# A change to a kernel

A Trainium2 kernel in raw Bass. Each change is traced through the code before it is run; then its result is given, and at the end why.

## The inputs

The reference program's inputs, by name, type and shape:

~~~text
x: float32 [16, 512, 256]
adj: float32 [512, 512]
L0_gnn_Wq: float32 [256, 256]
L0_gnn_Wk: float32 [256, 256]
L0_gnn_Wv: float32 [256, 256]
L1_gnn_weight: float32 [256, 256]
L1_gnn_bias: float32 [256]
L2_gnn_w3_w: float32 [256, 512]
L2_gnn_w3_b: float32 [256]
L2_gnn_u3_w: float32 [256, 256]
L2_gnn_u3_b: float32 [256]
L2_gnn_w4_w: float32 [256, 512]
L2_gnn_w4_b: float32 [256]
L2_gnn_w5_w: float32 [256, 512]
L2_gnn_w5_b: float32 [256]
L2_gnn_u5_w: float32 [256, 256]
L2_gnn_u5_b: float32 [256]
L3_gnn_Wq: float32 [256, 256]
L3_gnn_bq: float32 [256]
L3_gnn_Wk: float32 [256, 256]
L3_gnn_bk: float32 [256]
L3_gnn_Wv: float32 [256, 256]
L3_gnn_bv: float32 [256]
L3_gnn_Wo: float32 [256, 256]
L3_gnn_bo: float32 [256]
~~~

## The kernel

This version passes the check below. Parts that the changes do not touch are left out, as marked.

~~~python
import numpy as np
from contextlib import ExitStack
import concourse.bass as bass
from concourse import mybir
F32 = mybir.dt.float32
F32R = mybir.dt.float32r
ALU = mybir.AluOpType
ACT = mybir.ActivationFunctionType
AX = mybir.AxisListType
P = 128
LANES = 2
STEPS = 3
HEADS = 8
EPS = 1e-5
NEG = 1.0e9
def gnn_stack(nc, x, adj, wq0, wk0, wv0, w1, b1, w3, bw3, u3, bu3, w4, bw4, w5, bw5, u5, bu5,
              wq, bq, wk, bk, wv, bv, wo, bo, out):
    B, N, D = x.shape
    NT = N // P
    DT = D // P
    ITERS = B // LANES
    HD = D // HEADS
    PAIRS = HEADS // 2
# ... lines 24 to 29 stand in the diff
    with ExitStack() as ctx:
        def sb(name, shape, dt=F32):
            return ctx.enter_context(nc.sbuf_tensor(name, shape, dt))
        def sem(name):
            return ctx.enter_context(nc.semaphore(name))
        def sems(name, n=LANES):
            return [sem(f"{name}{k}") for k in range(n)]
# ... lines 37 to 40 left out
        W = {n: sb(f"W_{n}", [P, 2, DT, D], F32R) for n in wnames}
        Wo = sb("W_o", [P, 2, PAIRS, D], F32R)
        ident = sb("ident", [P, P])
        ones1 = sb("ones1", [P, 1])
        b1row = sb("b1row", [P, D])
        crow = sb("crow", [P, D])
        cols = sb("cols", [P, 10, DT])
        BW3, BU3, BW4, BW5, BU5, BQ, BK, BZ, BR, BH = range(10)
        bv4 = sb("bv4", [P, PAIRS])
        dinv = sb("dinv", [P, NT])
        dtmp = sb("dtmp", [P, 3, NT])
        mhalf = sb("mhalf", [P, 8])
        xn = sb("xn", [P, LANES, NT, D])
        stats = sb("stats", [P, LANES, NT, 6])
        mv = sb("mv", [P, LANES, NT, 2])
        veps = sb("veps", [P, LANES, NT])
        rstd = sb("rstd", [P, LANES, NT])
# ... lines 58 to 67 stand in the diff
        def rview(unit, a, b, units=1):
            return ra[:, unit * UNIT:(unit + units) * UNIT].rearrange("p (s a b) -> p s a b", a=a, b=b)
        def f32(v):
            return v.bitcast(F32)
        H, L = 0, 1
        XNS = [rview(0, NT, D), rview(1, NT, D)]
        HTS = [rview(2, DT, N), rview(3, DT, N)]
        AB = [rview(4, DT, N), rview(5, DT, N)]
        RELH = [ra[:, (2 + l) * UNIT:(3 + l) * UNIT].rearrange("p (a b) -> p a b", a=NT) for l in range(2)]
        RELL = [ra[:, (4 + l) * UNIT:(5 + l) * UNIT].rearrange("p (a b) -> p a b", a=NT) for l in range(2)]
        STK = rview(0, 2, N, units=2)
        SRC = [rview(2, 4, N, units=2), rview(4, 4, N, units=2)]
        VP = ra[:, 6 * UNIT:8 * UNIT].rearrange("p (a e c) -> p a e c", e=2, c=P)
        X3T = rview(8, DT, N)
        PT = rview(9, 2, N, units=2)
        REL = [fview(0, NT, N), fview(NT * N, NT, N)]
# ... lines 84 to 90 stand in the diff
        def natural(b):
# ... lines 92 to 98 stand in the diff
        y_ps = sems("y_ps"); y_h = sems("y_h"); y_l = sems("y_l")
        s_ps = sems("gram_ps"); rel_f = sems("rel_masked"); rel_h = sems("rel_h"); rel_l = sems("rel_l")
        sq_f = sems("rel_squared"); sq_s = sems("squares_summed"); ssq_ps = sems("ssq_ps")
        ssq_c = sems("ssq_copied"); rn_r = sems("rnorm_ready")
        u_ps = sems("u_ps"); u_h = sems("u_h"); u_l = sems("u_l"); o_ps = sems("o_ps")
# ... lines 104 to 110 stand in the diff
        tp_ps = sems("hn_ps")
        a_ps = sem("a_ps"); a_h = sem("a_h"); a_l = sem("a_l")
        r_ps = sem("r_ps"); r_t = sem("r_tanh"); z_ps = sem("z_ps"); z_t = sem("z_tanh")
        v_ps = sem("hv_ps"); v_t = sem("hv_tanh"); rh_l = sem("rh_l")
        x3_r = sems("x3_ready"); x3_ps = sems("x3T_ps"); x3_h = sems("x3T_h"); x3_l = sems("x3T_l")
        q_ps = sems("q_ps"); k_ps = sems("k_ps"); vv_ps = sems("v_ps")
        q_h = sems("q_h"); k_h = sems("k_h"); vv_h = sems("v_h")
        q_l = sems("q_l"); k_l = sems("k_l"); vv_l = sems("v_l")
        stk = sems("stacked", 4)
        sc_ps = sem("score_ps"); ttr = sem("score_masked"); ex = sem("score_exp"); nrm = sem("prob_ready")
        rs_r = sem("row_sum_inverted")
        pt_ps = sem("probT_ps"); pt_h = sem("probT_h"); pt_l = sem("probT_l"); pv = sem("pv_done")
# ... lines 123 to 129 stand in the diff
            eng.sem_inc(gates[who], 1)
        block = ctx.enter_context(nc.Block())
        st3, st4, st5 = [fview(k * DT * 2 * D, DT, 2 * D) for k in range(3)]
# ... lines 133 to 138 left out
        def _(sp):
# ... lines 140 to 160 left out
            for l in range(LANES):
                sp.sem_inc(out_done[l], 16)
            with sp.Fori(0, ITERS) as it:
                for n in range(HEADJOBS):
                    l, h, slot = n // HEADS, n % HEADS, n % 4
                    if h == 0:
# ... lines 167 to 176 stand in the diff
                    for k, parts in ((0, (0, 0, 1, 1)), (1, (2, 3, 2, 3))):
                        for c, part in enumerate(parts):
                            sp.dma_start(f32(STK[c * HD:(c + 1) * HD, slot, k, :]),
                                         f32(SRC[l][r:r + HD, g, part, :])).then_inc(stk[slot], 16)
                    if n == HEADS + 6:
                        sp.wait_ge(x4_r[0], it + 1)
# ... lines 183 to 190 left out
        def _(gp):
# ... lines 192 to 200 left out
            with gp.Fori(0, ITERS) as it:
                done = [0]
                def link(ins):
                    done[0] += 1
                    ins.then_inc(c_pool, 1)
                    gp.wait_ge(c_pool, it * PCHAIN + done[0])
                def rstd_of(l, k):
# ... lines 208 to 213 stand in the diff
                    gp.dma_start(xn[:, l, :, :], xv[l][it]).then_inc(x_in[l], 16)
                    gp.wait_ge(x_in[l], it * 16 + 16)
                    settle(gp, "pool")
# ... lines 217 to 261 stand in the diff
        @block.scalar
        def _(act):
            def copy(dst, src):
                return nc.scalar.copy(dst, src)
            act.wait_ge(q_prep, 12)
            copy(W["w1"][:, H], st1).then_inc(q_act, 1)
# ... lines 268 to 271 left out
            for k, name in enumerate(["wv0", "w4", "wd", "w5", "u3", "u5", "g0"]):
                act.wait_ge(q_pe, k + 1)
                copy(W[name][:, H], ps[:, k, :].rearrange("p (a b) -> p a b", a=DT)).then_inc(q_act, 1)
            for t in range(NT):
                act.wait_ge(q_pe, 9 + t)
                copy(adjT[:, H, t], ps[:, t, :]).then_inc(q_act, 1)
            act.sem_inc(z_t, 1)
# ... lines 279 to 325 stand in the diff
                                                       bias=cols[:, BZ, d:d + 1], scale=0.5)
                        ins.then_inc(z_t, 1)
                        act.wait_ge(v_ps, m)
                        for d in range(DT):
# ... lines 330 to 339 stand in the diff
                        ins = nc.scalar.activation(SRC[l][:, d, 2 * k], ps[:, b + d], ACT.Identity,
                                                   bias=cols[:, bias, d:d + 1])
                    ins.then_inc(sem_h[l], 1)
                def v_hi(l, b):
                    act.wait_ge(vv_ps[l], v)
# ... lines 345 to 376 stand in the diff
        def _(dve):
            TT, STT, TS = nc.vector.tensor_tensor, nc.vector.scalar_tensor_tensor, nc.vector.tensor_scalar
# ... lines 379 to 430 left out
            with dve.Fori(0, ITERS) as it:
                v = it + 1
                done = [0]
                def link(ins):
                    done[0] += 1
                    ins.then_inc(c_dve, 1)
                    dve.wait_ge(c_dve, it * CHAIN + done[0])
# ... lines 438 to 444 stand in the diff
                    settle(dve, "dve")
                    for t in range(NT):
# ... lines 447 to 454 stand in the diff
                                     ALU.subtract, ALU.mult)
                        link(ins)
# ... lines 457 to 468 stand in the diff
                        TT(REL[l][:, t], pair(4 * l + 2 * c), adj_n[:, t], ALU.mult).then_inc(rel_f[l], 1)
                    for c in range(2):
                        t = slice(2 * c, 2 * c + 2)
# ... lines 472 to 537 stand in the diff
                        ins = STT(SRC[l][:, d, 2 * k + L], ps[:, b + d], cols[:, bias, d:d + 1],
                                  f32(SRC[l][:, d, 2 * k]), ALU.add, ALU.subtract)
                    ins.then_inc(sem_l[l], 1)
                def v_lo(l, b):
                    dve.wait_ge(vv_h[l], v)
                    src = natural(b).rearrange("p t (j e c) -> p (t j) e c", e=2, c=HD)
# ... lines 544 to 569 stand in the diff
                                scalar=3.0e38, op0=ALU.add, op1=ALU.min, accum_out=nmax[:, g:g + 1]
                            ).then_inc(ttr, 1)
                    def prob_lo(q):
                        if 0 <= n < HEADJOBS:
# ... lines 574 to 583 stand in the diff
                        pr = n // 2 - 1
                        tile, k = (pr % PAIRS) // 2, 2 * (pr % 2)
                        lo(SRC[pr // PAIRS][:, tile, k + L], ps[:, 2 + pr % 2], SRC[pr // PAIRS][:, tile, k + H],
# ... lines 587 to 594 stand in the diff
            mm = nc.tensor.matmul
            def mm3(dst, w_h, w_l, m_h, m_l, first, last, again=False):
# ... lines 597 to 599 left out
            def through(b, w, src, first=True, last=True, again=False):
                for o in range(DT):
                    c = slice(o * P, (o + 1) * P)
                    for d in range(DT):
                        ins = mm3(ps[:, b + o, :], w[:, H, d, c], w[:, L, d, c], src[:, H, d], src[:, L, d],
                                  first and d == 0, last and d == DT - 1, again)
                return ins
# ... lines 607 to 613 left out
            def to_natural(b, src, w):
                dst = natural(b)
                for t in range(NT):
                    c = slice(t * P, (t + 1) * P)
                    for d in range(DT):
                        ins = mm3(dst[:, t], src[:, H, d, c], src[:, L, d, c], w[:, H, d], w[:, L, d],
                                  d == 0, d == DT - 1)
                return ins
            def transpose_nodes(b, src):
                for d in range(DT):
                    for t in range(NT):
                        ins = nc.tensor.transpose(ps[:, b + d, t * P:(t + 1) * P], src[:, t, d * P:(d + 1) * P],
                                                  ident[:, :])
                return ins
            def transpose_features(b, src):
                dst = natural(b)
                for t in range(NT):
                    for d in range(DT):
                        ins = nc.tensor.transpose(dst[:, t, d * P:(d + 1) * P], src[:, d, t * P:(t + 1) * P],
                                                  ident[:, :])
                return ins
# ... lines 635 to 651 left out
            for t in range(NT):
                for s in range(NT):
                    ins = nc.tensor.transpose(ps[:, t, s * P:(s + 1) * P], adj_n[:, s, t * P:(t + 1) * P],
                                              ident[:, :])
                ins.then_inc(q_pe, 1)
# ... lines 657 to 669 stand in the diff
                        for d in range(DT):
# ... lines 671 to 681 stand in the diff
                    for t in range(NT):
# ... lines 683 to 770 stand in the diff
                    if n == HEADS or n == HEADJOBS:
                        l = n // HEADS - 1
                        pe.wait_ge(ot_l, it * (HEADJOBS // 2) + n // 2)
                        dst = natural(2)
# ... lines 775 to 795 left out
    args.append(nc.dram_tensor("out_0", shape, F32, kind="ExternalOutput").ap())
# ... lines 797 to 799 left out
~~~

## The check

Each version is built for the chip and then run in the instruction-level simulator with its race detector on. The run must end, and the outputs must be finite and agree with the reference within bounds. A version can fail by a data race, a semaphore race, a deadlock, NaN or inf, wrong values, a read of memory that it has not written, or a refusal by the build. The simulator fills memory that was never written with NaN and refuses most reads of bytes that still belong to an earlier tile.

## Change 1, to the kernel above

~~~diff
--- before.py
+++ after.py
@@ -24,6 +24,7 @@
     HEADJOBS = LANES * HEADS
     QT = NT * HEADJOBS
     UNIT = 2 * DT * N
+    RING = 3 * NT
     assert NT * D == DT * N and HD == 32 and N == 512 and D == 256
     xv = x.rearrange("(i l) (t p) d -> l i p t d", l=LANES, p=P)
     ov = out.rearrange("(i l) (t p) d -> l i p t d", l=LANES, p=P)
@@ -58,10 +59,10 @@
         rsd = sb("rsd", [P, LANES, NT])
         ssq = sb("ssq", [P, LANES, NT])
         rnorm = sb("rnorm", [P, LANES, NT])
-        nmax = sb("nmax", [P, 8])
-        esum = sb("esum", [P, 8])
-        rsum = sb("rsum", [P, 8])
-        fa = sb("fa", [P, 5 * DT * N])
+        nmax = sb("nmax", [P, RING])
+        esum = sb("esum", [P, RING])
+        rsum = sb("rsum", [P, RING])
+        fa = sb("fa", [P, RING * N])
         ra = sb("ra", [P, 11 * UNIT], F32R)
         def fview(word, a, b):
             return fa[:, word:word + a * b].rearrange("p (a b) -> p a b", a=a)
@@ -84,7 +85,7 @@
         XS = [fview(0, NT, D), fview(NT * N, NT, D)]
         hT = [fview(0, DT, N), fview(DT * N, DT, N)]
         tr, tz, thv = [fview((2 + k) * DT * N, DT, N) for k in range(3)]
-        SC = fview(0, 8, N)
+        SC = fview(0, RING, N)
         ps = ctx.enter_context(nc.psum_tensor("ps", [P, 8, N], F32))
         def pair(b):
             return ps[:, b:b + 2, :]
@@ -92,7 +93,7 @@
             return ps[:, b:b + 2, :].rearrange("p b (t d) -> p (b t) d", d=D)
         q_w = sem("setup_loads"); q_adj = sem("setup_adj_load"); q_prep = sem("setup_dve")
         q_act = sem("setup_act"); q_pe = sem("setup_pe"); q_pool = sem("setup_pool")
-        c_dve = sem("dve_chain"); c_dve2 = sem("dve_chain_l2"); c_pool = sem("pool_chain")
+        c_dve = sem("dve_chain"); c_pool = sem("pool_chain")
         x_in = sems("x_loaded"); out_done = sems("out_stored")
         xT_ps = sems("xT_ps"); xT_h = sems("xT_h"); xT_l = sems("xT_l")
         xs_l = sems("x_split")
@@ -104,7 +105,7 @@
         ln_v = sems("ln_var"); ln_r = sems("ln_rstd")
         x1s_f = sems("x1_scaled"); x1s_h = sems("x1s_h"); x1s_l = sems("x1s_l"); xb_r = sems("x1_plus_bias")
         t_ps = sems("t_ps"); t_h = sems("t_h"); t_l = sems("t_l"); o1_ps = sems("o1_ps")
-        x2_r = sems("x2_ready"); x2_h = sems("x2_h")
+        x2_r = sems("x2_ready")
         hT_ps = sems("hT_ps"); hT_h = sems("hT_h")
         h_f = sems("h_ready"); hT_l = sems("hT_l")
         xn_h = sems("hn_h"); xn_l = sems("hn_l")
@@ -123,7 +124,7 @@
         ot_h = sem("ot_h"); ot_l = sem("ot_l")
         yo_ps = sems("attn_out_ps"); yo_r = sems("attn_out_read"); xc_r = sems("x3_plus_const")
         x4_r = sems("x4_ready")
-        CHAIN, CHAIN2, PCHAIN = 28, 8, 2
+        CHAIN, PCHAIN = 50, 2
         Q_PREP_ALL, Q_PE_ALL = 40, 12
         gates = {"dve": sem("dve_gate"), "pool": sem("pool_gate"), "sp": sem("sp_gate")}
         def settle(eng, who):
@@ -167,10 +168,6 @@
                         sp.wait_ge(q_l[l], it + 1)
                         sp.wait_ge(k_l[l], it + 1)
                         settle(sp, "sp")
-                    if n == 0:
-                        for m in range(LANES):
-                            sp.wait_ge(x3_r[m], it + 1)
-                        settle(sp, "sp")
                     if n >= 4:
                         sp.wait_ge(sc_ps, it * QT + (n - 3) * NT)
                     g, r = h // 4, (h % 4) * HD
@@ -208,6 +205,21 @@
                     gp.wait_ge(ln_v[l], it * 4 + (k + 1))
                     nc.gpsimd.tensor_tensor(rstd[:, l, :], veps[:, l, :], mhalf[:, 0:NT],
                                             ALU.pow).then_inc(ln_r[l], 1)
+                def squares(l):
+                    gp.wait_ge(sq_f[l], it + 1)
+                    for t in range(1, NT):
+                        nc.gpsimd.tensor_tensor(REL[l][:, 0], REL[l][:, 0], REL[l][:, t],
+                                                ALU.add).then_inc(sq_s[l], 1)
+                        if t < NT - 1:
+                            gp.wait_ge(sq_s[l], it * (NT - 1) + t)
+                def rnorm_of(l):
+                    gp.wait_ge(ssq_c[l], it + 1)
+                    nc.gpsimd.tensor_tensor(rnorm[:, l, :], ssq[:, l, :], mhalf[:, 0:NT],
+                                            ALU.pow).then_inc(rn_r[l], 1)
+                def add_row(l, row, signal):
+                    for t in range(NT):
+                        ins = nc.gpsimd.tensor_tensor(xn[:, l, t], xn[:, l, t], row[:, :], ALU.add)
+                    ins.then_inc(signal[l], 1)
                 for l in range(LANES):
                     gp.wait_ge(out_done[l], it * 16 + 16)
                     settle(gp, "pool")
@@ -217,45 +229,34 @@
                     link(nc.gpsimd.tensor_scalar(XNS[l][:, H], xn[:, l], 1.0, 1.0, ALU.mult, ALU.mult))
                     nc.gpsimd.tensor_tensor(XNS[l][:, L], xn[:, l], f32(XNS[l][:, H]),
                                             ALU.subtract).then_inc(xs_l[l], 1)
-                for l in range(LANES):
-                    gp.wait_ge(sq_f[l], it + 1)
-                    for t in range(1, NT):
-                        ins = nc.gpsimd.tensor_tensor(REL[l][:, 0], REL[l][:, 0], REL[l][:, t], ALU.add)
-                        if t < NT - 1:
-                            ins.then_inc(sq_s[l], 1)
-                            gp.wait_ge(sq_s[l], it * (NT - 1) + t)
-                        else:
-                            ins.then_inc(sq_s[l], 1)
-                for l in range(LANES):
-                    gp.wait_ge(ssq_c[l], it + 1)
-                    nc.gpsimd.tensor_tensor(rnorm[:, l, :], ssq[:, l, :], mhalf[:, 0:NT],
-                                            ALU.pow).then_inc(rn_r[l], 1)
-                    rstd_of(l, 0)
-                for l in range(LANES):
-                    gp.wait_ge(x1s_f[l], it + 1)
-                    for t in range(NT):
-                        ins = nc.gpsimd.tensor_tensor(xn[:, l, t], xn[:, l, t], b1row[:, :], ALU.add)
-                    ins.then_inc(xb_r[l], 1)
-                for l in range(LANES):
-                    rstd_of(l, 1)
-                for l in range(LANES):
-                    rstd_of(l, 2)
+                squares(0)
+                rnorm_of(0)
+                rstd_of(0, 0)
+                squares(1)
+                rnorm_of(1)
+                gp.wait_ge(x1s_f[0], it + 1)
+                add_row(0, b1row, xb_r)
+                rstd_of(1, 0)
+                gp.wait_ge(x1s_f[1], it + 1)
+                add_row(1, b1row, xb_r)
+                rstd_of(0, 1)
+                rstd_of(1, 1)
+                rstd_of(0, 2)
+                rstd_of(1, 2)
                 for l in range(LANES):
                     gp.wait_ge(x3_ps[l], it + 1)
-                    for t in range(NT):
-                        ins = nc.gpsimd.tensor_tensor(xn[:, l, t], xn[:, l, t], crow[:, :], ALU.add)
-                    ins.then_inc(xc_r[l], 1)
+                    add_row(l, crow, xc_r)
                 for n in range(HEADJOBS):
                     gp.wait_ge(ex, it * QT + (n + 1) * NT)
-                    s0 = (n % 2) * NT
+                    s0 = (n % 3) * NT
                     nc.gpsimd.tensor_tensor(rsum[:, s0:s0 + NT], esum[:, s0:s0 + NT], mhalf[:, 4:4 + NT],
-                                                  ALU.pow).then_inc(rs_r, 1)
+                                            ALU.pow).then_inc(rs_r, 1)
                     gp.wait_ge(rs_r, it * HEADJOBS + (n + 1))
                     settle(gp, "pool")
                     for t in range(NT):
                         nc.gpsimd.tensor_scalar(SC[:, s0 + t], SC[:, s0 + t], rsum[:, s0 + t:s0 + t + 1], 1.0,
                                                 ALU.mult, ALU.mult).then_inc(nrm, 1)
-                    if n == HEADS + 2:
+                    if n == HEADS + 3:
                         rstd_of(0, 3)
                 rstd_of(1, 3)
                 assert done[0] == PCHAIN
@@ -279,47 +280,47 @@
             act.sem_inc(v_t, 1)
             with act.Fori(0, ITERS) as it:
                 v = it + 1
-                for l in range(LANES):
-                    act.wait_ge(xT_ps[l], v)
-                    copy(HTS[l][:, H], pair(4 * l)).then_inc(xT_h[l], 1)
-                for l in range(LANES):
-                    act.wait_ge(y_ps[l], v)
-                    copy(AB[l][:, H], pair(4 * l + 2)).then_inc(y_h[l], 1)
-                for l in range(LANES):
+                def hi(dst, src, ready, signal, value=None):
+                    act.wait_ge(ready, v if value is None else value)
+                    copy(dst, src).then_inc(signal, 1)
+                def rel_hi(l):
                     for c in range(2):
-                        act.wait_ge(rel_f[l], it * 2 + (c + 1))
-                        copy(RELH[l][:, 2 * c:2 * c + 2], REL[l][:, 2 * c:2 * c + 2]).then_inc(rel_h[l], 1)
-                for l in range(LANES):
+                        t = slice(2 * c, 2 * c + 2)
+                        hi(RELH[l][:, t], REL[l][:, t], rel_f[l], rel_h[l], it * 2 + (c + 1))
+                def square(l):
                     act.wait_ge(rel_l[l], v)
                     nc.scalar.activation(REL[l][:, :, :], REL[l][:, :, :], ACT.Square).then_inc(sq_f[l], 1)
-                for l in range(LANES):
-                    act.wait_ge(u_ps[l], v)
-                    copy(AB[l][:, H], pair(4 * l)).then_inc(u_h[l], 1)
-                for l in range(LANES):
-                    act.wait_ge(x1s_f[l], v)
-                    copy(XNS[l][:, H], XS[l]).then_inc(x1s_h[l], 1)
-                for l in range(LANES):
-                    act.wait_ge(t_ps[l], v)
-                    copy(AB[l][:, H], pair(4 * l)).then_inc(t_h[l], 1)
-                for l in range(LANES):
-                    if l == 0:
-                        act.wait_ge(x2_r[0], v)
-                        copy(XNS[0][:, H], xn[:, 0]).then_inc(xn_h[0], 1)
-                    act.wait_ge(hT_ps[l], v)
-                    copy(HTS[l][:, H], pair(4 * l)).then_inc(hT_h[l], 1)
-                with act.Fori(0, STEPS) as j:
+                hi(HTS[0][:, H], pair(0), xT_ps[0], xT_h[0])
+                hi(AB[0][:, H], pair(2), y_ps[0], y_h[0])
+                rel_hi(0)
+                hi(HTS[1][:, H], pair(4), xT_ps[1], xT_h[1])
+                hi(AB[1][:, H], pair(6), y_ps[1], y_h[1])
+                square(0)
+                hi(AB[0][:, H], pair(0), u_ps[0], u_h[0])
+                rel_hi(1)
+                square(1)
+                hi(AB[1][:, H], pair(4), u_ps[1], u_h[1])
+                hi(XNS[0][:, H], XS[0], x1s_f[0], x1s_h[0])
+                hi(AB[0][:, H], pair(0), t_ps[0], t_h[0])
+                hi(XNS[1][:, H], XS[1], x1s_f[1], x1s_h[1])
+                hi(AB[1][:, H], pair(4), t_ps[1], t_h[1])
+                hi(XNS[0][:, H], xn[:, 0], x2_r[0], xn_h[0])
+                hi(HTS[0][:, H], pair(0), hT_ps[0], hT_h[0])
+                for j in range(STEPS):
                     for l in range(LANES):
-                        m = it * 6 + j * 2 + (l + 1)
+                        m = it * 6 + (j * 2 + l + 1)
                         o = 1 - l
-                        act.wait_ge(a_ps, m)
-                        copy(AB[0][:, H], pair(0)).then_inc(a_h, 1)
+                        hi(AB[0][:, H], pair(0), a_ps, a_h, m)
                         act.wait_ge(r_ps, m)
                         for d in range(DT):
                             ins = nc.scalar.activation(tr[:, d], ps[:, 2 + d], ACT.Tanh,
                                                        bias=cols[:, BR, d:d + 1], scale=0.5)
                         ins.then_inc(r_t, 1)
-                        act.wait_ge(tp_ps[o], it * (3 + o) + j + 1)
-                        copy(XNS[o][:, H], natural(6)).then_inc(xn_h[o], 1)
+                        if l == 0 and j == 0:
+                            hi(XNS[1][:, H], xn[:, 1], x2_r[1], xn_h[1], v)
+                            hi(HTS[1][:, H], pair(6), hT_ps[1], hT_h[1], it * 3 + 1)
+                        elif not (l == 1 and j == STEPS - 1):
+                            hi(XNS[o][:, H], natural(6), tp_ps[o], xn_h[o], it * 3 + (j + l))
                         act.wait_ge(z_ps, m)
                         for d in range(DT):
                             ins = nc.scalar.activation(tz[:, d], ps[:, 2 + d], ACT.Tanh,
@@ -330,10 +331,8 @@
                             ins = nc.scalar.activation(thv[:, d], ps[:, 4 + d], ACT.Tanh,
                                                        bias=cols[:, BH, d:d + 1])
                         ins.then_inc(v_t, 1)
-                        act.wait_ge(h_f[l], it * 4 + j + 2)
-                        copy(HTS[l][:, H], hT[l]).then_inc(hT_h[l], 1)
-                act.wait_ge(tp_ps[1], it * 4 + 4)
-                copy(XNS[1][:, H], natural(6)).then_inc(xn_h[1], 1)
+                        if j < STEPS - 1:
+                            hi(HTS[l][:, H], hT[l], h_f[l], hT_h[l], it * 4 + (j + 2))
                 def proj_hi(sem_ps, sem_h, l, b, k, bias):
                     act.wait_ge(sem_ps[l], v)
                     for d in range(DT):
@@ -345,32 +344,40 @@
                     src = natural(b).rearrange("p t (j e c) -> p (t j) e c", e=2, c=HD)
                     copy(VP[:, :, 0, 0:HD], src[:, :, 0])
                     copy(VP[:, :, 1, 2 * HD:3 * HD], src[:, :, 1]).then_inc(vv_h[l], 1)
-                for l in range(LANES):
-                    act.wait_ge(x3_ps[l], v)
-                    if l == 1:
-                        act.wait_ge(vv_ps[0], v)
-                    copy(X3T[:, H], pair(4)).then_inc(x3_h[l], 1)
-                    proj_hi(q_ps, q_h, l, 0, 0, BQ)
-                    proj_hi(k_ps, k_h, l, 2, 1, BK)
-                    if l == 0:
-                        v_hi(0, 6)
+                hi(X3T[:, H], pair(4), x3_ps[0], x3_h[0])
+                proj_hi(q_ps, q_h, 0, 0, 0, BQ)
+                proj_hi(k_ps, k_h, 0, 2, 1, BK)
+                v_hi(0, 4)
                 for n in range(-2, HEADJOBS + 1):
-                    for q in range(NT):
+                    if n == -2:
+                        hi(X3T[:, H], pair(6), x3_ps[1], x3_h[1])
+                    if n == -1:
+                        proj_hi(q_ps, q_h, 1, 4, 0, BQ)
+                    if n == 0:
+                        proj_hi(k_ps, k_h, 1, 6, 1, BK)
+                    def prob_hi(q):
+                        if 0 <= n < HEADJOBS:
+                            if n > 0:
+                                act.wait_ge(pv, it * QT + ((n - 1) * NT + q + 1))
+                            hi(PT[:, q, H], ps[:, 4 + q], pt_ps, pt_h, it * QT + (n * NT + q + 1))
+                    def exponentials(q):
                         if n + 2 < HEADJOBS:
-                            g = 4 * ((n + 2) % 2) + q
+                            g = ((n + 2) * NT + q) % RING
                             act.wait_ge(ttr, it * QT + ((n + 2) * NT + q + 1 + 2))
                             nc.scalar.activation(SC[:, g], SC[:, g], ACT.Exp, bias=nmax[:, g:g + 1], scale=-1.0,
                                                  accum_out=esum[:, g:g + 1]).then_inc(ex, 1)
-                        if 0 <= n < HEADJOBS:
-                            act.wait_ge(pt_ps, it * QT + (n * NT + q + 1))
-                            if n > 0:
-                                act.wait_ge(pv, it * QT + ((n - 1) * NT + q + 1))
-                            copy(PT[:, q, H], ps[:, 4 + q]).then_inc(pt_h, 1)
+                    prob_hi(0)
+                    prob_hi(1)
+                    exponentials(0)
+                    prob_hi(2)
+                    exponentials(1)
+                    prob_hi(3)
+                    exponentials(2)
+                    exponentials(3)
                     if n >= 2 and n % 2 == 0:
                         pr = n // 2 - 1
-                        act.wait_ge(pv, it * QT + n * NT)
-                        copy(SRC[pr // PAIRS][:, (pr % PAIRS) // 2, 2 * (pr % 2) + H], ps[:, 2 + pr % 2]
-                             ).then_inc(ot_h, 1)
+                        hi(SRC[pr // PAIRS][:, (pr % PAIRS) // 2, 2 * (pr % 2) + H], ps[:, 2 + pr % 2],
+                           pv, ot_h, it * QT + n * NT)
                     if n == HEADS:
                         v_hi(1, 0)
         @block.vector
@@ -438,7 +445,7 @@
                 def lo(dst, src, hi, wait_sem, value, signal):
                     dve.wait_ge(wait_sem, value)
                     TT(dst, src, f32(hi), ALU.subtract).then_inc(signal, 1)
-                def layer_norm(l, k, signal, scaled=False):
+                def statistics(l):
                     for t in range(NT):
                         ins = nc.vector.bn_stats(stats[:, l, t, :], xn[:, l, t, :])
                     link(ins)
@@ -447,8 +454,9 @@
                         ins = nc.vector.bn_aggr(mv[:, l, t, :], stats[:, l, t, :])
                     link(ins)
                     TS(veps[:, l, :], mv[:, l, :, 1], EPS, None, ALU.add).then_inc(ln_v[l], 1)
+                def normalize(l, k, signal):
                     dve.wait_ge(ln_r[l], it * 4 + (k + 1))
-                    if scaled:
+                    if k == 0:
                         link(TT(rsd[:, l, :], rstd[:, l, :], dinv[:, :], ALU.mult))
                         for t in range(NT):
                             ins = TS(XS[l][:, t], xn[:, l, t], mv[:, l, t, 0:1], rsd[:, l, t:t + 1],
@@ -457,12 +465,13 @@
                     for t in range(NT):
                         ins = TS(xn[:, l, t], xn[:, l, t], mv[:, l, t, 0:1], rstd[:, l, t:t + 1],
                                  ALU.subtract, ALU.mult)
-                    ins.then_inc(signal, 1)
-                for l in range(LANES):
-                    lo(HTS[l][:, L], pair(4 * l), HTS[l][:, H], xT_h[l], v, xT_l[l])
-                for l in range(LANES):
-                    lo(AB[l][:, L], pair(4 * l + 2), AB[l][:, H], y_h[l], v, y_l[l])
-                for l in range(LANES):
+                    ins.then_inc(signal[l], 1)
+                def residual(l, b, scale):
+                    for t in range(NT):
+                        ins = STT(xn[:, l, t], natural(b)[:, t], scale[:, t:t + 1], xn[:, l, t],
+                                  ALU.mult, ALU.add)
+                    link(ins)
+                def rel_of(l):
                     dve.wait_ge(s_ps[l], v)
                     for c in range(2):
                         t = slice(2 * c, 2 * c + 2)
@@ -472,66 +481,73 @@
                         dve.wait_ge(rel_h[l], it * 2 + (c + 1))
                         ins = TT(RELL[l][:, t], REL[l][:, t], f32(RELH[l][:, t]), ALU.subtract)
                     ins.then_inc(rel_l[l], 1)
-                for l in range(LANES):
-                    lo(AB[l][:, L], pair(4 * l), AB[l][:, H], u_h[l], v, u_l[l])
-                for l in range(LANES):
+                def after_layer_0(l):
                     dve.wait_ge(ssq_ps[l], v)
                     nc.vector.tensor_copy(ssq[:, l, :], ps[:, 4 * l, 0:NT]).then_inc(ssq_c[l], 1)
                     dve.wait_ge(rn_r[l], v)
                     dve.wait_ge(o_ps[l], v)
-                    for t in range(NT):
-                        ins = STT(xn[:, l, t], natural(4 * l + 2)[:, t], rnorm[:, l, t:t + 1], xn[:, l, t],
-                                  ALU.mult, ALU.add)
-                    link(ins)
-                    layer_norm(l, 0, x1s_f[l], scaled=True)
-                    lo(XNS[l][:, L], XS[l], XNS[l][:, H], x1s_h[l], v, x1s_l[l])
-                for l in range(LANES):
-                    lo(AB[l][:, L], pair(4 * l), AB[l][:, H], t_h[l], v, t_l[l])
-                for l in range(LANES):
+                    residual(l, 4 * l + 2, rnorm[:, l])
+                    statistics(l)
+                def after_layer_1(l):
                     dve.wait_ge(o1_ps[l], v)
                     dve.wait_ge(xb_r[l], v)
-                    for t in range(NT):
-                        ins = STT(xn[:, l, t], natural(4 * l + 2)[:, t], dinv[:, t:t + 1], xn[:, l, t],
-                                  ALU.mult, ALU.add)
-                    link(ins)
-                    layer_norm(l, 1, x2_r[l])
-                    if l == 0:
-                        lo(XNS[0][:, L], xn[:, 0], XNS[0][:, H], xn_h[0], it * 4 + 1, xn_l[0])
-                for l in range(LANES):
-                    dve.wait_ge(hT_h[l], it * 4 + 1)
-                    nc.vector.tensor_copy(hT[l], pair(4 * l)).then_inc(h_f[l], 1)
-                    TT(HTS[l][:, L], pair(4 * l), f32(HTS[l][:, H]), ALU.subtract).then_inc(hT_l[l], 1)
-                with dve.Fori(0, STEPS) as j:
-                    n2 = [0]
-                    def link2(ins):
-                        n2[0] += 1
-                        ins.then_inc(c_dve2, 1)
-                        dve.wait_ge(c_dve2, it * (STEPS * CHAIN2) + j * CHAIN2 + n2[0])
+                    residual(l, 4 * l + 2, dinv)
+                    statistics(l)
+                    normalize(l, 1, x2_r)
+                def enter_layer_2(l, b):
+                    dve.wait_ge(hT_h[l], it * 3 + 1)
+                    nc.vector.tensor_copy(hT[l], pair(b)).then_inc(h_f[l], 1)
+                    TT(HTS[l][:, L], pair(b), f32(HTS[l][:, H]), ALU.subtract).then_inc(hT_l[l], 1)
+                lo(HTS[0][:, L], pair(0), HTS[0][:, H], xT_h[0], v, xT_l[0])
+                lo(AB[0][:, L], pair(2), AB[0][:, H], y_h[0], v, y_l[0])
+                rel_of(0)
+                lo(HTS[1][:, L], pair(4), HTS[1][:, H], xT_h[1], v, xT_l[1])
+                lo(AB[1][:, L], pair(6), AB[1][:, H], y_h[1], v, y_l[1])
+                lo(AB[0][:, L], pair(0), AB[0][:, H], u_h[0], v, u_l[0])
+                rel_of(1)
+                after_layer_0(0)
+                lo(AB[1][:, L], pair(4), AB[1][:, H], u_h[1], v, u_l[1])
+                normalize(0, 0, x1s_f)
+                lo(XNS[0][:, L], XS[0], XNS[0][:, H], x1s_h[0], v, x1s_l[0])
+                after_layer_0(1)
+                lo(AB[0][:, L], pair(0), AB[0][:, H], t_h[0], v, t_l[0])
+                normalize(1, 0, x1s_f)
+                lo(XNS[1][:, L], XS[1], XNS[1][:, H], x1s_h[1], v, x1s_l[1])
+                after_layer_1(0)
+                lo(AB[1][:, L], pair(4), AB[1][:, H], t_h[1], v, t_l[1])
+                lo(XNS[0][:, L], xn[:, 0], XNS[0][:, H], xn_h[0], it * 3 + 1, xn_l[0])
+                enter_layer_2(0, 0)
+                after_layer_1(1)
+                def after_layer_2(l, count):
+                    dve.wait_ge(tp_ps[l], count)
+                    link(TT(xn[:, l], natural(6), xn[:, l], ALU.add))
+                    statistics(l)
+                for j in range(STEPS):
                     for l in range(LANES):
-                        m = it * 6 + j * 2 + (l + 1)
+                        m = it * 6 + (j * 2 + l + 1)
                         o = 1 - l
+                        last = l == 1 and j == STEPS - 1
                         lo(AB[0][:, L], pair(0), AB[0][:, H], a_h, m, a_l)
                         dve.wait_ge(r_t, m)
-                        link2(STT(tr, tr, 1.0, hT[l], ALU.add, ALU.mult))
-                        link2(nc.vector.tensor_copy(AB[1][:, H], tr))
+                        link(STT(tr, tr, 1.0, hT[l], ALU.add, ALU.mult))
+                        link(nc.vector.tensor_copy(AB[1][:, H], tr))
                         TT(AB[1][:, L], tr, f32(AB[1][:, H]), ALU.subtract).then_inc(rh_l, 1)
-                        lo(XNS[o][:, L], natural(6), XNS[o][:, H], xn_h[o], it * 4 + j + (1 if o == 1 else 2),
-                           xn_l[o])
+                        if l == 0 and j == 0:
+                            lo(XNS[1][:, L], xn[:, 1], XNS[1][:, H], xn_h[1], it * 3 + 1, xn_l[1])
+                            enter_layer_2(1, 6)
+                        elif not last:
+                            lo(XNS[o][:, L], natural(6), XNS[o][:, H], xn_h[o], it * 3 + (j + 1 + l),
+                               xn_l[o])
+                        else:
+                            after_layer_2(0, it * 3 + 3)
+                            normalize(0, 2, x3_r)
                         dve.wait_ge(v_t, m + 1)
-                        link2(TT(thv, thv, hT[l], ALU.subtract))
+                        link(TT(thv, thv, hT[l], ALU.subtract))
                         dve.wait_ge(z_t, m + 1)
-                        link2(STT(tz, tz, 1.0, thv, ALU.add, ALU.mult))
+                        link(STT(tz, tz, 1.0, thv, ALU.add, ALU.mult))
                         STT(hT[l], tz, 0.5, hT[l], ALU.mult, ALU.add).then_inc(h_f[l], 1)
-                        lo(HTS[l][:, L], hT[l], HTS[l][:, H], hT_h[l], it * 4 + j + 2, hT_l[l])
-                    assert n2[0] == CHAIN2, n2
-                for l in range(LANES):
-                    if l == 1:
-                        lo(XNS[1][:, L], natural(6), XNS[1][:, H], xn_h[1], it * 4 + 4, xn_l[1])
-                    dve.wait_ge(xn_l[l], it * 4 + 4)
-                    hs = fview(l * DT * N, NT, D)
-                    link(TT(hs, f32(XNS[l][:, H]), f32(XNS[l][:, L]), ALU.add))
-                    link(TT(xn[:, l], xn[:, l], hs, ALU.add))
-                    layer_norm(l, 2, x3_r[l])
+                        if j < STEPS - 1:
+                            lo(HTS[l][:, L], hT[l], HTS[l][:, H], hT_h[l], it * 3 + (j + 2), hT_l[l])
                 def proj_lo(sem_h, sem_l, l, b, k, bias):
                     dve.wait_ge(sem_h[l], v)
                     for d in range(DT):
@@ -544,26 +560,29 @@
                     TT(VP[:, :, 0, HD:2 * HD], src[:, :, 0], f32(VP[:, :, 0, 0:HD]), ALU.subtract)
                     TT(VP[:, :, 1, 3 * HD:4 * HD], src[:, :, 1], f32(VP[:, :, 1, 2 * HD:3 * HD]),
                        ALU.subtract).then_inc(vv_l[l], 1)
-                def finish(l):
+                def after_layer_3(l):
                     dve.wait_ge(yo_ps[l], v)
                     dve.wait_ge(xc_r[l], v)
-                    ins = TT(xn[:, l], natural(2), xn[:, l], ALU.add)
-                    ins.then_inc(yo_r[l], 1)
-                    dve.wait_ge(yo_r[l], v)
-                    layer_norm(l, 3, x4_r[l])
-                for l in range(LANES):
-                    lo(X3T[:, L], pair(4), X3T[:, H], x3_h[l], v, x3_l[l])
-                    proj_lo(q_h, q_l, l, 0, 0, BQ)
-                    proj_lo(k_h, k_l, l, 2, 1, BK)
-                    if l == 0:
-                        v_lo(0, 6)
+                    TT(xn[:, l], natural(2), xn[:, l], ALU.add).then_inc(yo_r[l], 1)
+                lo(X3T[:, L], pair(4), X3T[:, H], x3_h[0], v, x3_l[0])
+                proj_lo(q_h, q_l, 0, 0, 0, BQ)
+                after_layer_2(1, it * 3 + 3)
+                proj_lo(k_h, k_l, 0, 2, 1, BK)
+                normalize(1, 2, x3_r)
+                v_lo(0, 4)
                 for n in range(-2, HEADJOBS + 1):
+                    if n == -2:
+                        lo(X3T[:, L], pair(6), X3T[:, H], x3_h[1], v, x3_l[1])
+                    if n == -1:
+                        proj_lo(q_h, q_l, 1, 4, 0, BQ)
+                    if n == 0:
+                        proj_lo(k_h, k_l, 1, 6, 1, BK)
                     def masked(q):
                         if n + 2 < HEADJOBS:
-                            g = 4 * ((n + 2) % 2) + q
+                            g = ((n + 2) * NT + q) % RING
                             dve.wait_ge(sc_ps, it * QT + ((n + 2) * NT + q + 1))
-                            if n >= 0 and q == 0:
-                                dve.wait_ge(pt_ps, it * QT + (n + 1) * NT)
+                            if n >= 1 and q == 0:
+                                dve.wait_ge(pt_ps, it * QT + n * NT)
                             settle(dve, "dve")
                             nc.vector.tensor_tensor_reduce(
                                 out=SC[:, g], in0=ps[:, ((n + 2) * NT + q) % 2], in1=mask[:, q], scale=-1.0,
@@ -574,10 +593,10 @@
                             lo(PT[:, q, L], ps[:, 4 + q], PT[:, q, H], pt_h, it * QT + (n * NT + q + 1), pt_l)
                     masked(0)
                     masked(1)
+                    prob_lo(0)
                     masked(2)
-                    prob_lo(0)
+                    prob_lo(1)
                     masked(3)
-                    prob_lo(1)
                     prob_lo(2)
                     prob_lo(3)
                     if n >= 2 and n % 2 == 0:
@@ -587,8 +606,16 @@
                            ot_h, it * (HEADJOBS // 2) + (pr + 1), ot_l)
                     if n == HEADS:
                         v_lo(1, 0)
-                        finish(0)
-                finish(1)
+                        after_layer_3(0)
+                    if n == HEADS + 1:
+                        dve.wait_ge(yo_r[0], v)
+                        statistics(0)
+                    if n == HEADS + 2:
+                        normalize(0, 3, x4_r)
+                after_layer_3(1)
+                dve.wait_ge(yo_r[1], v)
+                statistics(1)
+                normalize(1, 3, x4_r)
                 assert done[0] == CHAIN, done
         @block.tensor
         def _(pe):
@@ -657,13 +684,13 @@
             pe.wait_ge(q_prep, Q_PREP_ALL)
             with pe.Fori(0, ITERS) as it:
                 v = it + 1
-                for l in range(LANES):
+                def x_transposed(l):
                     pe.wait_ge(x_in[l], it * 16 + 16)
                     transpose_nodes(4 * l, xn[:, l]).then_inc(xT_ps[l], 1)
-                for l in range(LANES):
+                def y_of(l):
                     pe.wait_ge(xT_l[l], v)
                     through(4 * l + 2, W["g0"], HTS[l]).then_inc(y_ps[l], 1)
-                for l in range(LANES):
+                def gram(l):
                     pe.wait_ge(y_l[l], v)
                     for t in range(NT):
                         c = slice(t * P, (t + 1) * P)
@@ -671,11 +698,11 @@
                             ins = mm3(ps[:, 4 * l + t, :], HTS[l][:, H, d, c], HTS[l][:, L, d, c],
                                       AB[l][:, H, d], AB[l][:, L, d], d == 0, d == DT - 1)
                     ins.then_inc(s_ps[l], 1)
-                for l in range(LANES):
+                def u_of(l):
                     pe.wait_ge(rel_l[l], v)
                     pe.wait_ge(xs_l[l], v)
                     gather(4 * l, XNS[l], RELH[l], RELL[l]).then_inc(u_ps[l], 1)
-                for l in range(LANES):
+                def out_0(l):
                     pe.wait_ge(u_l[l], v)
                     to_natural(4 * l + 2, AB[l], W["wv0"]).then_inc(o_ps[l], 1)
                     pe.wait_ge(sq_s[l], it * (NT - 1) + (NT - 1))
@@ -683,88 +710,109 @@
                         ins = mm(ps[:, 4 * l, t:t + 1], REL[l][:, 0, t * P:(t + 1) * P], ones1[:, :],
                                  start=True, stop=True)
                     ins.then_inc(ssq_ps[l], 1)
-                for l in range(LANES):
+                def t_of(l):
                     pe.wait_ge(x1s_l[l], v)
                     gather(4 * l, XNS[l], adjT[:, H], adjT[:, L]).then_inc(t_ps[l], 1)
-                for l in range(LANES):
+                def out_1(l):
                     pe.wait_ge(t_l[l], v)
                     to_natural(4 * l + 2, AB[l], W["w1"]).then_inc(o1_ps[l], 1)
-                for l in range(LANES):
+                def h_transposed(l, b):
                     pe.wait_ge(x2_r[l], v)
-                    transpose_nodes(4 * l, xn[:, l]).then_inc(hT_ps[l], 1)
-                with pe.Fori(0, STEPS) as j:
+                    transpose_nodes(b, xn[:, l]).then_inc(hT_ps[l], 1)
+                x_transposed(0)
+                y_of(0)
+                gram(0)
+                x_transposed(1)
+                y_of(1)
+                u_of(0)
+                gram(1)
+                out_0(0)
+                u_of(1)
+                out_0(1)
+                t_of(0)
+                out_1(0)
+                t_of(1)
+                h_transposed(0, 0)
+                out_1(1)
+                for j in range(STEPS):
                     for l in range(LANES):
-                        m = it * 6 + j * 2 + (l + 1)
+                        m = it * 6 + (j * 2 + l + 1)
                         o = 1 - l
-                        pe.wait_ge(xn_l[l], it * 4 + j + 1)
+                        pe.wait_ge(xn_l[l], it * 3 + (j + 1))
                         if l == 0:
-                            pe.wait_ge(hT_l[0], it * 4 + j + 1)
+                            pe.wait_ge(hT_l[0], it * 3 + (j + 1))
                         gather(0, XNS[l], adjT[:, H], adjT[:, L]).then_inc(a_ps, 1)
-                        pe.wait_ge(hT_l[l], it * 4 + j + 1)
+                        pe.wait_ge(hT_l[l], it * 3 + (j + 1))
                         pe.wait_ge(z_t, m)
                         through(2, W["u3"], HTS[l], last=False)
                         pe.wait_ge(a_l, m)
                         through(2, W["w4"], AB[0], first=False).then_inc(r_ps, 1)
                         pe.wait_ge(v_t, m)
-                        if l == 0:
-                            pe.wait_ge(hT_l[1], it * 4 + j + 1)
                         through(4, W["w5"], AB[0], last=False)
-                        pe.wait_ge(h_f[o], it * 4 + j + (1 if o == 1 else 2))
-                        transpose_features(6, hT[o]).then_inc(tp_ps[o], 1)
+                        if l == 0 and j == 0:
+                            h_transposed(1, 6)
+                        else:
+                            pe.wait_ge(h_f[o], it * 4 + (j + 1 + l))
+                            transpose_features(6, hT[o]).then_inc(tp_ps[o], 1)
                         pe.wait_ge(r_t, m)
                         through(2, W["wd"], AB[0], first=False, again=True).then_inc(z_ps, 1)
                         pe.wait_ge(rh_l, m)
                         through(4, W["u5"], AB[1], first=False).then_inc(v_ps, 1)
+                def x3_transposed(l, b):
+                    pe.wait_ge(x3_r[l], v)
+                    transpose_nodes(b, xn[:, l]).then_inc(x3_ps[l], 1)
+                x3_transposed(0, 4)
+                pe.wait_ge(x3_l[0], v)
+                through(0, W["wq"], X3T).then_inc(q_ps[0], 1)
                 pe.wait_ge(h_f[1], it * 4 + 4)
                 transpose_features(6, hT[1]).then_inc(tp_ps[1], 1)
-                for l in range(LANES):
-                    pe.wait_ge(x3_r[l], v)
-                    transpose_nodes(4, xn[:, l]).then_inc(x3_ps[l], 1)
-                    pe.wait_ge(x3_l[l], v)
-                    if l == 1:
-                        pe.wait_ge(q_l[0], v)
-                        pe.wait_ge(k_l[0], v)
-                    through(0, W["wq"], X3T).then_inc(q_ps[l], 1)
-                    through(2, W["wk"], X3T).then_inc(k_ps[l], 1)
-                    if l == 0:
-                        pe.wait_ge(xn_l[1], it * 4 + 4)
-                        to_natural(6, X3T, W["wv"]).then_inc(vv_ps[0], 1)
-                pe.wait_ge(q_l[1], v)
-                pe.wait_ge(k_l[1], v)
-                pe.wait_ge(vv_l[0], v)
+                through(2, W["wk"], X3T).then_inc(k_ps[0], 1)
+                to_natural(4, X3T, W["wv"]).then_inc(vv_ps[0], 1)
                 for n in range(-2, HEADJOBS + 1):
+                    if n == -2:
+                        x3_transposed(1, 6)
+                    if n == -1:
+                        pe.wait_ge(x3_l[1], v)
+                        pe.wait_ge(vv_l[0], v)
+                        through(4, W["wq"], X3T).then_inc(q_ps[1], 1)
+                    if n == 0:
+                        through(6, W["wk"], X3T).then_inc(k_ps[1], 1)
+                        pe.wait_ge(q_l[1], v)
+                        pe.wait_ge(k_l[1], v)
                     if 0 <= n < HEADJOBS:
                         pe.wait_ge(nrm, it * QT + (n + 1) * NT)
-                        for k in range(NT):
-                            if n > 0:
-                                pe.wait_ge(pt_l, it * QT + ((n - 1) * NT + k + 1))
-                            for q in range(NT):
-                                ins = nc.tensor.transpose(ps[:, 4 + k, q * P:(q + 1) * P],
-                                                          SC[:, 4 * (n % 2) + q, k * P:(k + 1) * P], ident[:, :])
-                            ins.then_inc(pt_ps, 1)
-                    if n + 2 < HEADJOBS:
-                        s = n + 2
-                        pe.wait_ge(stk[s % 4], it * (128 * HEADJOBS // 4) + 128 * (s // 4 + 1))
-                        if s == HEADS + 3:
-                            pe.wait_ge(vv_l[1], v)
-                        for q in range(NT):
-                            pe.wait_ge(ttr, it * QT + (s * NT + q + 1))
-                            mm(ps[:, (s * NT + q) % 2, :], STK[:, s % 4, 0, q * P:(q + 1) * P], STK[:, s % 4, 1, :],
-                               start=True, stop=True).then_inc(sc_ps, 1)
+                    s = n - 1
+                    pr = s // 2
                     if n >= 1:
-                        s = n - 1
-                        pr = s // 2
                         if s % 2 == 0 and pr % PAIRS >= 2:
                             pe.wait_ge(ot_l, it * (HEADJOBS // 2) + (pr - 1))
                         if s == HEADS:
                             pe.wait_ge(yo_r[0], v)
                             pe.wait_ge(vv_l[1], v)
-                        for k in range(NT):
+                    if n == HEADS + 1:
+                        pe.wait_ge(vv_l[1], v)
+                    for k in range(NT):
+                        if n >= 1:
                             pe.wait_ge(pt_l, it * QT + (s * NT + k + 1))
-                            mm(ps[:, 2 + pr % 2, :], VP[:, k * PAIRS + pr % PAIRS, s % 2, :], PT[:, k, H],
-                               start=s % 2 == 0 and k == 0, stop=False)
-                            mm(ps[:, 2 + pr % 2, :], VP[:, k * PAIRS + pr % PAIRS, s % 2, :], PT[:, k, L],
-                               start=False, stop=s % 2 == 1 and k == NT - 1).then_inc(pv, 1)
+                        if 0 <= n < HEADJOBS:
+                            for q in range(NT):
+                                ins = nc.tensor.transpose(ps[:, 4 + k, q * P:(q + 1) * P],
+                                                          SC[:, (n * NT + q) % RING, k * P:(k + 1) * P],
+                                                          ident[:, :])
+                            ins.then_inc(pt_ps, 1)
+                        if n >= 1:
+                            w = VP[:, k * PAIRS + pr % PAIRS, s % 2, :]
+                            mm(ps[:, 2 + pr % 2, :], w, PT[:, k, H], start=s % 2 == 0 and k == 0, stop=False)
+                            mm(ps[:, 2 + pr % 2, :], w, PT[:, k, L], start=False,
+                               stop=s % 2 == 1 and k == NT - 1).then_inc(pv, 1)
+                        if n + 2 < HEADJOBS:
+                            g = (n + 2) * NT + k
+                            if k == 0:
+                                slot = (n + 2) % 4
+                                pe.wait_ge(stk[slot], it * (128 * HEADJOBS // 4) + 128 * ((n + 2) // 4 + 1))
+                            pe.wait_ge(ttr, it * QT + (g + 1))
+                            mm(ps[:, g % 2, :], STK[:, slot, 0, k * P:(k + 1) * P], STK[:, slot, 1, :],
+                               start=True, stop=True).then_inc(sc_ps, 1)
                     if n == HEADS:
                         pe.wait_ge(ttr, it * QT + ((n + 3) * NT + 2))
                         to_natural(0, X3T, W["wv"]).then_inc(vv_ps[1], 1)
~~~

### Trace

1. The diff, in order.
 - RING = 3*NT = 12. nmax, esum and rsum grow from 8 to 12 columns, fa from 5120 to 6144 words, and SC from 8 to 12 slots.
 - c_dve2 and x2_h go; CHAIN goes from 28 to 50.
 - SP loses its n == 0 wait on x3_r and the settle after it.
 - Pool: squares, rnorm_of and add_row become helpers, the lanes interleave, and slots become n % 3.
 - ACT: lanes interleave, STEPS is unrolled, lane 1 enters layer 2 through pair(6), and head work is reordered.
 - DVE: layer_norm splits into statistics and normalize, layer 2 ends straight from natural(6), and head work is reordered.
 - PE: the same interleave. x3 of lane 0 moves to pair(4) ahead of the last hT[1] transpose, lane 1's projections move into the head loop, and banks 4 to 7 are reassigned.

2. Space. Per partition: ra is 11*2048*4 = 90112 bytes. Eleven W names are visible at 4096 each, 45056. Wo is 8192, xn 8192, fa 24576, ident 512, b1row and crow 2048, and the small tensors about 760. The declarations of adjT, adj_n and mask are left out; as fp32 of the shapes used they would take 16384 + 8192 + 8192. The sum is about 212.2 KB (212,216 bytes) against the 212,992 that the Trainium skill's SBUF page gives as usable (about 208 KiB). Tight, but nothing printed exceeds it.

3. DVE chain count. after_layer_0 has residual 1 + statistics 2, times 2 lanes = 6. normalize(l, 0) has 2 each = 4, running 10. after_layer_1 adds 6, running 16. Six steps with 4 links each add 24, running 40. after_layer_2 adds 3*2 = 6, running 46. Final statistics add 4, giving 50 = CHAIN. The assert holds.

4. Layer-2 counters, it = 0. tp_ps[1] rises at (j,l) = (1,0), (2,0) and the last transpose: 3. tp_ps[0] rises at (0,1), (1,1), (2,1): 3. ACT waits j + l: (0,1) 1, (1,0) 1, (1,1) 2, (2,0) 2. These match. xn_h for lane 1 is 1, 2, 3 at l = 0, against DVE's j+1+l = 1, 2, 3. h_f is one entry plus three steps = 4, and PE's h_f[o] >= j+1+l gives 2 at (0,1), 2 at (1,0), 4 at (2,1). All counts are reachable and exact.

5. Does the layer 0 and 1 interleave deadlock or clobber? RELH[0] is HTS[0] and RELL[0] is AB[0]; both are written after s_ps[0], so gram(0) has read them. Pool runs squares(0), rnorm(0), rstd(0,0), squares(1); DVE's normalize(0,0) needs only the third, and after_layer_0(1) follows it. PE's t_of(0) needs x1s_l[0], which DVE gives before after_layer_0(1). out_1(0), which after_layer_1(0) needs, precedes t_of(1). No cycle appears.

6. Banks 6 and 7 in the steps. h_transposed(1, 6) waits x2_r[1], after DVE read natural(6) in residual. At (0,1) PE waits hT_l[1] >= 1 before reusing the pair; at (1,0) it waits xn_l[0] >= 2. The final hT[1] transpose follows x3_r[0], which comes after `link(TT(xn[:, l], natural(6), xn[:, l], ALU.add))` of lane 0. Pair 6 is covered.

7. Banks 4 and 5 at the end of the steps. At (2,1), m = 6, PE issues `through(4, W["u5"], AB[1], first=False).then_inc(v_ps, 1)`. ACT then waits v_ps >= 6 and reads `ps[:, 4 + d]` in the Tanh into thv, finally raising v_t to 7. PE's next instructions are `pe.wait_ge(x3_r[l], v)` and `transpose_nodes(b, xn[:, l])` with l = 0, b = 4, writing banks 4 and 5. Does x3_r[0] imply that ACT finished the Tanh?
 On DVE at (2,1) the order is: rh_l incremented, then the last branch `after_layer_2(0, it * 3 + 3)` and `normalize(0, 2, x3_r)`, and only then `dve.wait_ge(v_t, m + 1)`. So x3_r[0] is raised before DVE has looked at v_t = 7. after_layer_2(0) depends on tp_ps[0] = 3, issued by PE before wd and u5. normalize depends on ln_r[0], from Pool's rstd_of(0, 2), which waits only on ln_v[0]. Neither touches v_ps or v_t.

8. Could another PE wait close it? PE's v_t waits are `pe.wait_ge(v_t, m)`. With the initial increment, m = 6 means the fifth Tanh, not the sixth. z_t is likewise for the previous step. r_t = 6 comes before ACT's thv Tanh. The removed order had `pe.wait_ge(h_f[1], it * 4 + 4)` ahead of every x3 transpose, and h_f[1] = 4 follows DVE's v_t wait. In the new order that wait stands after x3_transposed(0, 4) and the wq pass. The x3_l[0] wait also comes after the transposes. Nothing orders the Tanh read before the write.

9. Does timing matter? Once rh_l is out, DVE and Pool work through layer norm while PE runs u5. If x3_r[0] is already up when u5 ends, the transposes start as ACT begins reading the same banks on the same partitions. The Trainium skill's PSUM page says the hardware neither arbitrates nor stalls a TensorE write against a ScalarE access to one bank and quadrant, and reports a collision. If x3_r[0] is later, the pair is still unordered by any semaphore.

10. Remaining places. SC: masked at n waits pt_ps >= n*NT, and slot (n+2) % 3 = (n-1) % 3 was last read by head n-1's transposes, covered. Slots 0 to 3 lie over hT; sc_ps follows PE's last hT[1] transpose. STK lies over XNS, whose last gathers precede q_ps[0] on PE, so dropping SP's x3_r wait is covered by q_l[0]: DVE's xn path no longer reads XNS. Lane 1's q at pair(4) waits vv_l[0], and head 0 transposes wait q_l[1] and k_l[1]. These close.

11. Forecast: the counts and rings hold, but the lane 0 x3 transpose into banks 4 and 5 is unordered with the last step's Tanh read in every iteration. A race report on PSUM is expected first; wrong values would be only a consequence.

Verdict before the run: it fails with a data race (chance of passing: 6 in 100).

### Result

The version failed with a data race.

~~~text
PsumBankConflict: PSUM bank conflict (core 0): PE WRITE(ps) and the earlier Activation READ(ps) both use PSUM bank 4, partitions 0-31, and nothing orders them: the earlier instruction is Activation instruction #85 and engine PE is only synchronized with Activation instructions through #82.
Prior Instruction I-789 : ACT Activation wait:S[hv_ps]>=R[Activation_tmp_778] out=[dt.float32@fa_set+4096:[[6144, 128], [1, 512]]] in=[dt.float32@ps_set+2048:[[4096, 128], [1, 512]], dt.float32@cols_set+18:[[20, 128], [1, 1]], 1, 0] func=ActivationFunctionType.Tanh 
Current Instruction I-3416 :  PE Matmult wait:S[x3_ready0]>=R[PE_tmp_2474] out=[dt.float32@ps_set+2048:[[4096, 128], [1, 128]]] in=[dt.float32@ident_set:[[128, 128], [1, 128]], dt.float32@xn_set:[[2048, 128], [1, 128]]] start_tensor_calc=True stop_tensor_calc=True is_transpose=True tile_size=(128, 128) tile_position=(0, 0) 
~~~

## Trying a fix

Step 7 found it: Activation #85, the Tanh reading bank 4 under hv_ps, meets PE's I-3416, the x3 transpose held only by x3_ready0. PE knows ACT through #82. It must also wait for the sixth Tanh, v_t at it * 6 + 7, before `x3_transposed(0, 4)`.

~~~diff
--- before.py
+++ after.py
@@ -762,4 +762,5 @@
                     pe.wait_ge(x3_r[l], v)
                     transpose_nodes(b, xn[:, l]).then_inc(x3_ps[l], 1)
+                pe.wait_ge(v_t, it * 6 + 7)
                 x3_transposed(0, 4)
                 pe.wait_ge(x3_l[0], v)
~~~

v_t starts at 1 and gains 6 per iteration, so the new value is exactly the last Tanh, covering banks 4 and 5. That Tanh needs only v_ps, z_ps and earlier work that PE has already issued, so no cycle appears and no space is added. Banks 2 and 3 are covered by the later h_f[1] wait. The remaining risk is a second ordering fault in the reworked head loop, hidden by this one. Chance of passing: 84 in 100.

The patched version deadlocked.

~~~text
DeadlockException: Deadlock detected!
simulate(): machine quiescent with 22 timeline(s) still parked — deadlock:
  core 0 I-1615: parked on SemWait { wait: SyncWait { sync_type: semaphore, id: 177, ant_name: Some("hT_h1"), wait_mode: sem_ge_reg, wait_value: None, wait_reg: Some("DVE_tmp_1559") }, receive_overhead_ns: 7 }
  core 0 I-1616: parked on DeviceAcquire { device: Engine { engine: DVE, component: WAIT_STAGE }, role: OTHER, parts: DeviceParts { mask: 65535, mode: 0 } }
  core 0 I-1618: parked on DeviceAcquire { device: Engine { engine: DVE, component: WAIT_STAGE }, role: OTHER, parts: DeviceParts { mask: 65535, mode: 0 } }
  core 0 I-2920: parked on SemWait { wait: SyncWait { sync_type: semaphore, id: 181, ant_name: Some("hT_l1"), wait_mode: sem_ge_reg, wait_value: None, wait_reg: Some("PE_tmp_2786") }, receive_overhead_ns: 12 }
[cut]
~~~

### A second try, on top of the first

The first fault is gone: no bank conflict is reported, and another fault that it hid now shows. In the printed part DVE is parked on hT_h1 and PE on hT_l1; the rest is cut. hT_h[1] first rises in ACT's `hi(HTS[1][:, H], pair(6), hT_ps[1], hT_h[1], it * 3 + 1)`, and the last argument is the value awaited on hT_ps[1]. Only `h_transposed(1, 6)` raises that semaphore, once per iteration. At it = 0 the value is 1 and is met; at it = 1 it is 4 while the count can be only 2. ACT stops, DVE's `enter_layer_2(1, 6)` never raises hT_l[1], and PE stops. The change brought this line in; step 4 counted only it = 0. The wait must be v, as lane 0's is by default. The other three-per-iteration values match their signals.

~~~diff
--- before.py
+++ after.py
@@ -319,5 +319,5 @@
                         if l == 0 and j == 0:
                             hi(XNS[1][:, H], xn[:, 1], x2_r[1], xn_h[1], v)
-                            hi(HTS[1][:, H], pair(6), hT_ps[1], hT_h[1], it * 3 + 1)
+                            hi(HTS[1][:, H], pair(6), hT_ps[1], hT_h[1], v)
                         elif not (l == 1 and j == STEPS - 1):
                             hi(XNS[o][:, H], natural(6), tp_ps[o], xn_h[o], it * 3 + (j + l))
~~~

With v, ACT awaits 1 at it = 0 and 2 at it = 1, the counts that PE's transpose gives. hT_h[1] and hT_l[1] still rise three times per iteration, as their waiters expect, and tp_ps, xn_h, xn_l and h_f also recount for it = 1. The first iteration is unchanged and appears to have run clean. The open risk is a hazard across the iteration boundary that was not yet reached. Chance of passing: 90 in 100.

The patched version passed the check.

The run confirms that both waits together pass the check; the first was also run alone and deadlocked, the second was not tested alone, and the patched version was not run on a chip. The patch cures both faults: the Tanh is now ordered, and the count can be met. It gives up overlap of lane 0's x3 transposes with the last Tanh; hoisting the h_f[1] wait would also order them, but later. The printed part of the deadlock message does not show ACT's wait on `hT_ps[1]`; the passing run, which differs from the deadlocked one only in that value, bears the reading out.

## Why change 1 failed

The deciding rule is bank and quadrant exclusion, stated by the message and by the Trainium skill's PSUM page. In the earlier kernel `pe.wait_ge(h_f[1], it * 4 + 4)` stood ahead of every x3 transpose, and DVE raised that count only after it had seen the last `v_t`. A chip is at risk too: an overlap raises an error and can corrupt the read.

The second fault has its own rule: a wait inside a loop may ask only for what its semaphore can have received by that trip. The earlier ACT code kept to it with `act.wait_ge(hT_ps[l], v)`.

The trace in hindsight. The forecast of the first failure was right. Step 7 decided it, and step 8 ruled out the other waits.

Step 4 takes it = 0, where its figures hold, but it never lists `hT_ps`, and its close, "All counts are reachable and exact", is false beyond the first trip. Step 11 repeats the error in "the counts and rings hold". The race stopped the first run before this could show; the first try's run then deadlocked, and the patched version waits for `v` there.

Step 1 says that x3 of lane 0 "moves to pair(4)"; the earlier kernel already wrote it there with `transpose_nodes(4, xn[:, l])`, and only its place in the order changed.

Step 2 rested on left-out shapes for `adjT`, `adj_n` and `mask`; the run got past the build.

To carry over. When a reordering lets a PE write into a PSUM bank start on an earlier signal, check that the signal still follows the last access, read or write, that ACT or DVE makes to that bank in the quadrants written. Check each wait value against how often its own semaphore rises per trip, beyond the first trip.
